# A change to a kernel

A Trainium2 kernel in Tile. Each change is traced through the code before it is run; then its result is given, and at the end why.

## The inputs

The reference program's inputs, by name, type and shape:

~~~text
x: float32 [16, 384, 16, 16]
L0_conv_qk_w: float32 [768, 384]
L0_conv_alpha: float32 [1, 12, 1, 1]
L0_conv_beta: float32 [1, 12, 1, 1]
L0_conv_gamma: float32 [1, 12, 1, 1]
L1_conv_dw_w: float32 [384, 1, 7, 7]
L1_conv_dw_b: float32 [384]
L1_conv_ln_g: float32 [384]
L1_conv_ln_b: float32 [384]
L1_conv_w1: float32 [384, 1536]
L1_conv_b1: float32 [1536]
L1_conv_grn_g: float32 [1536]
L1_conv_grn_b: float32 [1536]
L1_conv_w2: float32 [1536, 384]
L1_conv_b2: float32 [384]
L2_conv_fusion_w: float32 [384, 768]
L2_conv_fusion_b: float32 [384]
L2_conv_ln_w: float32 [384]
L2_conv_ln_b: float32 [384]
L3_conv_bn1_w: float32 [384]
L3_conv_bn1_b: float32 [384]
L3_conv_bn1_m: float32 [384]
L3_conv_bn1_v: float32 [384]
L3_conv_cw1: float32 [384, 384]
L3_conv_cb1: float32 [384]
L3_conv_dw: float32 [384, 1, 3, 3]
L3_conv_db: float32 [384]
L3_conv_bn2_w: float32 [384]
L3_conv_bn2_b: float32 [384]
L3_conv_bn2_m: float32 [384]
L3_conv_bn2_v: float32 [384]
L3_conv_cw2: float32 [384, 384]
L3_conv_cb2: float32 [384]
L3_conv_qkv_w: float32 [1152, 384]
L3_conv_proj_w: float32 [384, 384]
L3_conv_proj_b: float32 [384]
L3_conv_ln_w: float32 [384]
L3_conv_ln_b: float32 [384]
L3_conv_mlp_w1: float32 [384, 1536]
L3_conv_mlp_b1: float32 [1536]
L3_conv_mlp_w2: float32 [1536, 384]
L3_conv_mlp_b2: float32 [384]
~~~

## The kernel

This version passes the check below. Parts that the changes do not touch are left out, as marked.

~~~python
from contextlib import ExitStack
import concourse.bass as bass
import concourse.tile as tile
from concourse import mybir
from concourse.bass import ts
from concourse.masks import make_identity
from concourse._compat import with_exitstack
F32 = mybir.dt.float32
AF = mybir.ActivationFunctionType
ALU = mybir.AluOpType
AX = mybir.AxisListType
PSUM = bass.MemoryType.PSUM
P = 128
C = 384
NC = C // P
NB = 2
NF = 8
HW = 16
S = HW * HW
N = NF * S
HD = 32
NPAIR = C // (2 * HD)
FF = 4 * C
NFC = FF // P
BLK = 512
NBLK = N // BLK
NIP = NBLK
NQC = N // P
FIRST = NBLK * NQC // 2 + 12
TURNS = (
    (0, ((0, 0), (0, 1), (0, 2), (0, 3),)),
    (1, ((0, 0),)),
    (0, ((1, 0),)),
    (1, ((0, 1),)),
    (0, ((1, 1), (1, 3), (1, 2),)),
    (1, ((0, 3), (1, 3), (1, 1), (0, 2), (1, 0), (1, 2),)),
)
AFTER = ('x4', 0, 1)
RANK = {
    "mid": ((-31.5, 12.6, 13.4, 26.4), (47.9, 35.9, 5.0, 27.6)),
    "l1": ((44.4, 45.7, 42.4, 2.5), (44.0, 2.7, 67.3, 28.3)),
    "l3c": ((24.3, 27.1, 86.1, -2.6), (119.2, 77.8, 21.7, 84.0)),
    "conv": 105.6,
}
SLACK = 0.16
JUNK = 2
ADDS = ((4, 4, 4, 4), (4, 4, 4, 4))
XB, YB, SB = 12, 2, 22
TB = BLK // P
RB = 2 * HW
HD3 = 48
MOST = 1e18
NJ = 4
PJ = 2 * HD3
NZ = PJ + 2
_VECS = [
# ... lines 57 to 64 left out
_WIDE = ["L1_b1", "L1_grn_g", "L1_grn_b", "L3_mlp_b1"]
_COL, _NCOL = {}, 0
# ... lines 67 to 73 left out
    def __init__(self, tc, engine):
        self.tc, self.engine, self.last = tc, engine, None
    def __getattr__(self, name):
        make = getattr(self.engine, name)
        def pinned(*args, **kw):
            self.last = self.tc.keep_in_program_order(make(*args, **kw))
            return self.last
        return pinned
LAG = {"PE": 0.2, "ACT": 0.14, "DVE": 0.12}
class Op:
    def __init__(self, engine, length, after=(), takes=(), gives=(), makes=None, lag=None, table=None):
        self.engine, self.length, self.after = engine, length, after
        self.lag = LAG.get(engine, 0.0) if lag is None else lag
        self.takes, self.gives, self.makes, self.table = takes, gives, makes, table
        self.ready = None
class Plan:
    def __init__(self, room):
        self.room = {tag: [0.0] * n for tag, n in room.items()}
        self.free_at = {e: 0.0 for e in ("PE", "ACT", "DVE", "SP")}
        self.made, self.table = {}, None
    def start(self, op):
        at = self.free_at.get(op.engine, 0.0)
# ... lines 96 to 109 left out
        at = self.start(op)
# ... lines 111 to 122 left out
        self.table = op.table or self.table
    def level(self, later):
        at = max(self.free_at.values())
        self.free_at = {e: at + later.get(e, 0.0) for e in self.free_at}
    def mark(self, key):
        self.made[key] = Op(None, 0.0, lag=0.0)
        self.made[key].ready = 0.0
    def step(self, task):
        if task.head is None or self.start(task.head) is None:
            return False
        self.run(task.head)
        task.advance()
        return True
    def holds(self, task, tag):
        return task.head is not None and not any(t == tag for t, _ in task.head.takes)
    def all(self, tasks, slack):
        while True:
            starts = []
            for t in tasks:
                at = None if t.head is None else self.start(t.head)
                if at is not None:
                    starts.append((at, t.rank, t))
            if not starts:
                assert all(t.head is None for t in tasks), [t.name for t in tasks if t.head]
                return
            first = min(starts, key=lambda s: s[:2])[0] + slack
            self.step(min((s for s in starts if s[0] <= first), key=lambda s: (s[1], s[0]))[2])
class Task:
    def __init__(self, name, rank, ops):
        self.name, self.rank, self.ops = name, rank, ops
        self.head = next(ops, None)
    def advance(self):
        self.head = next(self.ops, None)
def channel_means(dve, pool, X, cols, b):
    parts = pool.tile([P, NC, NBLK], F32, tag="parts", name=f"parts_{b}")
    gm = pool.tile([P, NC], F32, tag="gm", name=f"gm_{b}")
    def part(n):
        dve.tensor_reduce(parts[:, :, n], X[b][n], AX.X, ALU.add)
    def whole():
        dve.tensor_reduce(gm, parts, AX.X, ALU.add)
        dve.scalar_tensor_tensor(gm, gm, -1.0 / N, cols("gamma"), ALU.mult, ALU.mult)
    return gm, [*(lambda n=n: part(n) for n in range(NBLK)), whole]
def attention_general(tc, X, L0, block, col, cols, ident, first_loads):
    nc = tc.nc
    with ExitStack() as actx:
        wqp = actx.enter_context(tc.tile_pool(name="wqp", bufs=1))
        wqk_sb = wqp.tile([P, NC, 2, C], F32, name="wqk_sb")
        first_loads(wqk_sb)
        vp = actx.enter_context(tc.tile_pool(name="vp", bufs=NQC))
        qkp = actx.enter_context(tc.tile_pool(name="qkp", bufs=2))
        ep = actx.enter_context(tc.tile_pool(name="ep", bufs=2))
        np_ = actx.enter_context(tc.tile_pool(name="np", bufs=4))
        sp = actx.enter_context(tc.tile_pool(name="sp", bufs=2))
        ps1 = actx.enter_context(tc.tile_pool(name="ps1", bufs=2, space=PSUM))
        ps2 = actx.enter_context(tc.tile_pool(name="ps2", bufs=2, space=PSUM))
        psa = actx.enter_context(tc.tile_pool(name="psa", bufs=2, space=PSUM))
        def bank(name):
            return ps1.tile([P, BLK], F32, tag="bank", name=name)
        for b in range(NB):
            V = []
            for t in range(NQC):
# ... lines 184 to 188 left out
                v = vp.tile([P, NPAIR, 3, HD], F32, tag="v", name=f"v_{b}_{t}")
# ... lines 190 to 200 left out
            for pr in range(NPAIR):
                g, half = pr // 2, pr % 2
                q = qkp.tile([P, N], F32, tag="q", name=f"q_{b}_{pr}")
                k = qkp.tile([P, N], F32, tag="k", name=f"k_{b}_{pr}")
                for n in range(NBLK):
                    pp = bank(f"qk_{b}_{pr}_{n}")
                    for w in range(2):
                        for c in range(NC):
                            nc.tensor.matmul(
                                pp[ts(w, 2 * HD), :],
                                wqk_sb[:, c, w, ts(pr, 2 * HD)],
                                X[b][n][:, c, :],
# ... lines 213 to 228 left out
                mx = sp.tile([P, 2 * NQC, NBLK], F32, tag="mx", name=f"mx_{b}_{pr}")
# ... lines 230 to 240 left out
                nm = sp.tile([P, 2 * NQC], F32, tag="nm", name=f"nm_{b}_{pr}")
# ... lines 242 to 244 left out
                nmT = sp.tile([2 * NQC, P], F32, tag="nmT", name=f"nmT_{b}_{pr}")
# ... lines 246 to 253 left out
                for n in range(NBLK):
                    av = psa.tile([P, BLK], F32, tag="av", name=f"av_{b}_{pr}_{n}")
                    for t in range(NQC):
                        st = ps2.tile([P, 2, BLK], F32, tag="st", name=f"st_{b}_{pr}_{n}_{t}")
# ... lines 258 to 266 left out
                        e = ep.tile([P, 2, BLK], F32, tag="e", name=f"e_{b}_{pr}_{n}_{t}")
# ... lines 268 to 276 left out
                    if half == 0:
                        va[n] = np_.tile([P, BLK], F32, tag="va", name=f"va_{b}_{g}_{n}")
                        dn[n] = np_.tile([P, BLK], F32, tag="dn", name=f"dn_{b}_{g}_{n}")
# ... lines 280 to 283 left out
                    if half == 1:
                        xg = np_.tile([P, BLK], F32, tag="xg", name=f"xg_{b}_{g}_{n}", bufs=1)
# ... lines 286 to 292 left out
                        nc.vector.reciprocal(dn[n], dn[n])
                        nc.vector.tensor_tensor(va[n], va[n], dn[n], ALU.mult)
                        nc.vector.scalar_tensor_tensor(
                            L0[b][n][:, g, :], va[n], col("beta", g), xg, ALU.mult, ALU.add
                        )
def attention(tc, X, L0, block, small, col, cols, ident, ones, load_qk, banks, fill, bound):
    nc = tc.nc
    pe, act, dve = (InOrder(tc, e) for e in (nc.tensor, nc.scalar, nc.vector))
    units = [(b, g) for b in range(NB) for g in range(NC)]
    with ExitStack() as actx:
        pool = lambda name, bufs, **kw: actx.enter_context(tc.tile_pool(name=name, bufs=bufs, **kw))
        wqk_sb = pool("wqp", 1).tile([P, NC, 2, C], F32, name="wqk_sb")
        load_qk(wqk_sb)
        ep = pool("ep", 8)
        sp = pool("sp", 4)
        op = pool("op", 2)
        pst = pool("pst", 3, space=PSUM)
        pacc = pool("pacc", 1, space=PSUM)
        def bank2(name):
            return pst.tile([P, 2, BLK], F32, tag="st", name=name)
        banks.append(lambda name: bank2(name)[:, 0, :])
        fill(-1)
        def projections(b, g):
            made = {w: [None] * NBLK for w in "qkv"}
            u = b * NC + g
            def qk(j, n):
                w = "qk"[j]
                pp = bank2(f"p{w}_{u}_{n}")
                for c in range(NC):
                    pe.matmul(
                        pp[:, 0, :],
                        wqk_sb[:, c, j, ts(g, P)],
                        X[b][n][:, c, :],
                        start=(c == 0),
                        stop=(c == NC - 1),
                    )
                o = made[w][n] = small(f"{w}_{u}_{n}")
                (act.copy if j == 0 else dve.tensor_copy)(o, pp[:, 0, :])
                return 2.7 - 0.6 * j
            def values(n):
                pp = bank2(f"pv_{u}_{n}")
                for t in range(TB):
                    pe.transpose(pp[:, 0, ts(t, P)], X[b][n][:, g, ts(t, P)], ident)
                o = made["v"][n] = small(f"v_{u}_{n}")
                act.copy(o, pp[:, 0, :])
                return 0.5
            step = lambda f, *a: lambda: f(*a)
            early = [step(qk, 1, 0), step(qk, 0, 0), step(values, 0)]
            early += [step(qk, 1, 1), step(qk, 1, 2), step(values, 1)]
            early += [step(qk, 1, 3), step(values, 2), step(values, 3)]
            late = [step(qk, 0, n) for n in range(1, NBLK)]
            return made, early, late
        due = {}
        def unit(u, made, gm):
# ... lines 347 to 350 left out
            def scores(n, t):
                es = []
                for i in range(2):
                    es.append(ep.tile([P, 2, BLK], F32, tag="e", name=f"e_{u}_{n}_{t}_{i}"))
# ... lines 355 to 367 left out
            def weighted(n, t, es):
                if t == 0:
                    acc["av"] = pacc.tile([P, BLK], F32, tag="av", name=f"av_{u}_{n}")
# ... lines 371 to 379 left out
                for i in range(2):
                    if at == 0:
                        sums[i] = es[i]
                    elif at == 1:
                        s = sp.tile([P, 2, BLK], F32, tag="s", name=f"s_{u}_{n}_{t}_{i}")
# ... lines 385 to 399 left out
                if t == NQC - 1:
                    va = op.tile([P, BLK], F32, tag="va", name=f"va_{u}_{n}")
                    act.activation(va, acc["av"], AF.Copy, scale=1.0)
                    xg = op.tile([P, BLK], F32, tag="xg", name=f"xg_{u}_{n}")
# ... lines 404 to 407 left out
            def weights(n, t, summed, at):
                if t == adds[n] - 1 and at.start == 0:
                    acc["dn"] = pacc.tile([P, BLK], F32, tag="dn", name=f"dn_{u}_{n}")
                for h in range(4):
                    pe.matmul(
                        acc["dn"][HD * h : HD * (h + 1), at],
                        ones[:, :HD],
                        summed[h // 2][:, h % 2, at],
                        start=(t == adds[n] - 1 and at.start == 0),
                        stop=(t == NQC - 1),
                    )
            def finish(n, va, xg):
# ... lines 420 to 422 left out
                r = op.tile([P, BLK], F32, tag="r", name=f"r_{u}_{n}")
                act.activation(r, acc["dn"], AF.Identity, accum_out=bound[:, 0, k : k + 1])
                def invert(i):
                    dve.reciprocal(r[:, ts(i, P)], r[:, ts(i, P)])
                def scale():
                    junk = op.tile([P, BLK], F32, tag="junk", name=f"junk_{u}_{n}", bufs=1)
                    act.activation(junk, r, AF.Identity, accum_out=bound[:, 1, k : k + 1])
                    dve.tensor_tensor(va, va, r, ALU.mult)
                def put():
                    dve.scalar_tensor_tensor(
                        L0[b][n][:, g, :], va, col("beta", g), xg, ALU.mult, ALU.add
                    )
# ... lines 435 to 439 left out
        for b, (_, steps) in enumerate(means):
            for i, s in enumerate(steps):
                due[b * NC * NBLK * NQC - 36 * b + 3 * i] = [s]
        made, early, late_steps = projections(*units[0])
        for s in early:
            s()
        before = None
        for u, (b, g) in enumerate(units):
# ... lines 448 to 452 left out
            for n in range(NBLK):
                for t in range(NQC):
# ... lines 455 to 459 left out
                    if t in (0, 4, 8) and steps:
                        added = steps.pop(0)()
                    fill((u * NBLK + n) * NQC + t, added)
            assert not steps
        before()
        while due:
# ... lines 466 to 469 left out
def conv_seq_kernel(
    ctx: ExitStack,
    tc: tile.TileContext,
    x: bass.AP,
    wqk: bass.AP,
    vecs: bass.AP,
    w1: bass.AP,
    w2: bass.AP,
    fusion_wT: bass.AP,
    cw1T: bass.AP,
# ... lines 480 to 487 left out
):
    nc = tc.nc
    fast = unsafe is not None
    const = ctx.enter_context(tc.tile_pool(name="const", bufs=1))
    blocks = ctx.enter_context(tc.tile_pool(name="blocks", bufs=XB))
    def block(name, tag="x"):
        return blocks.tile([P, NC, BLK], F32, tag=tag, name=name, bufs=XB if tag == "x" else YB)
    X = {b: [block(f"x_{b}_{n}") for n in range(NBLK)] for b in range(NB)}
    vec = const.tile([P, _NCOL], F32, name="vec")
    mk = const.tile([P, NZ + PJ], F32, name="mk")
    def load_x(b, n):
        nc.sync.dma_start(X[b][n], x[:, b, ts(n, BLK)].rearrange("(c p) n -> p c n", p=P))
    def load_qk(t, groups=range(NC)):
        for g in groups:
            for j in range(2):
                nc.sync.dma_start(
                    t[:, :, j, ts(g, P)], wqk[:, j, ts(g, P)].rearrange("(c p) o -> p c o", p=P)
                )
    def first_loads(t):
        load_qk(t, [0])
        for n in range(NBLK):
            load_x(0, n)
        load_qk(t, range(1, NC))
        nc.sync.dma_start(mk, masks)
        for n in range(NBLK):
            load_x(1, n)
    nc.scalar.dma_start(vec, vecs)
    ident = const.tile([P, P], F32, name="ident")
    make_identity(nc, ident)
    ones = const.tile([P, P], F32, name="ones")
    nc.vector.memset(ones, 1.0)
    def col(name, c, k=0):
        at, n = _COL[name]
        return vec[:, at + c * n + k : at + c * n + k + 1]
    def cols(name, n=NC):
        at, _ = _COL[name]
        return vec[:, at : at + n]
    def constant(value, name):
        t = const.tile([P, 1], F32, name=name)
        nc.vector.memset(t, value)
        return t
    eps6, eps5 = constant(1e-6, "eps6"), constant(1e-5, "eps5")
    minus1, half1 = constant(-1.0, "minus1"), constant(0.5, "half1")
    bn = []
    for k, bias in (("L3_bn1_", None), ("L3_bn2_", "L3_db")):
        sc = const.tile([P, NC], F32, name=f"sc_{k}")
        sh = const.tile([P, NC], F32, name=f"sh_{k}")
# ... lines 535 to 545 left out
    dw3 = const.tile([P, NC, 9], F32, name="dw3")
# ... lines 547 to 552 left out
    fb = const.tile([P, NC], F32, name="fb")
    cb1 = const.tile([P, NC], F32, name="cb1")
    bound = const.tile([P, 2, NB * NC * NBLK], F32, name="bound")
    pe, act, dve = (InOrder(tc, e) for e in (nc.tensor, nc.scalar, nc.vector))
    banks = []
    pools = {}
    def open_pool(name, bufs, **kw):
        pools[name] = ctx.enter_context(tc.tile_pool(name=name, bufs=bufs, **kw))
    def small(name):
        return pools["s"].tile([P, BLK], F32, tag="s", name=name)
    def mm(name):
        return banks[-1](name)
    def load(pool, name, src, shape, pn=P):
        t = pools[pool].tile([P, *shape], F32, tag=pool, name=name)
        nc.sync.dma_start(t[:pn], src.rearrange("(k p) o -> p k o", p=pn))
        return t
    def vector(n, **kw):
        return Op("DVE", 0.07 + 0.00104 * n, **kw)
    def fused(n, **kw):
        return Op("DVE", 0.13 + 0.00104 * n, **kw)
    def scalar(n, columns=0, **kw):
        return Op("ACT", 0.04 + 0.00086 * n + 0.1 * columns, **kw)
    def tensor(n, **kw):
        return Op("PE", 0.00168 * n, **kw)
    plan = Plan({"s": SB, "mm": 8, "x": XB - 2 * NBLK, "y": YB, "wa": NC, "wb": NC})
    L0 = {b: [None] * NBLK for b in range(NB)}
    Y, W = {}, {}
    FG = FF // NC
    NG = FG // P
    def weights(pool, w, k, first):
        yield Op("SP", 2.5, takes=[(pool, 1)], makes=(pool, first, k), lag=0.0 if pool == "wa" and first + k == 0 else 3.0)
        W[pool, first, k] = (
            load(pool, f"{pool}_{first}_{k}", w[:, ts(k, FG)], (NC, FG))
            if pool == "wa"
            else load(pool, f"{pool}_{first}_{k}", w[ts(k, FG), :], (NG, C))
        )
    def middle_weights():
# ... lines 590 to 597 left out
        for k in range(3):
            yield Op("SP", 2.0, makes=("qkv", k), lag=3.0)
            W["qkv"].append(load("wm", f"qkv_{k}", qkv_wT[:, ts(k, C)], (NC, C)))
        yield Op("SP", 2.0, makes="pw", lag=3.0)
        W["pw"] = load("wp", "pw", proj_wT, (NJ, C), pn=PJ)
    def fusion_bias():
        yield tensor(NC, takes=[("mm", 1)])
        pm = mm("pm")
        pe.matmul(pm[:, :NC], ones, cols("L2_fusion_b"), start=True, stop=True)
        fm = pools["tiny"].tile([P, 1], F32, tag="fm1", name="fm1")
        yield vector(NC, gives=[("mm", 1)])
        dve.tensor_reduce(fm, pm[:, :NC], AX.X, ALU.add)
        yield vector(NC)
        dve.scalar_tensor_tensor(
            fb, fm.to_broadcast([P, NC]), -1.0 / C, cols("L2_fusion_b"), ALU.mult, ALU.add
        )
    def prepare():
        for k in range(2):
            fw = pools["tiny"].tile([P, NC], F32, tag="fm", name=f"fm_{k}")
# ... lines 617 to 635 left out
        yield vector(NC, gives=[("mm", 1)])
# ... lines 637 to 641 left out
    def safety():
        yield vector(2 * NB * NC * NBLK, after=[("hid", 0, 1, 0)])
        top = pools["tiny"].tile([P, 1], F32, tag="top", name="top")
        dve.tensor_reduce(top, bound, AX.XY, ALU.max)
        yield tensor(P, takes=[("mm", 1)])
        pt = mm("pt")
        pe.transpose(pt[:1, :P], top, ident)
        yield vector(P, gives=[("mm", 1)])
        flag = pools["tiny"].tile([1, 1], F32, tag="flag", name="flag")
# ... lines 651 to 654 left out
        dve.tensor_copy(unsafe, flag)
    def depthwise(y, src, weight, bias, taps, last, **kw):
        r = taps // 2
        s3, y3 = (t.rearrange("p (h w) -> p h w", w=RB) for t in (src, y))
        prev = scalar(BLK, 2, **kw)
        yield prev
        act.activation(y, src, AF.Identity, scale=weight(r * taps + r), bias=bias)
# ... lines 662 to 679 left out
    def together(*parts):
        parts = [[next(p), p] for p in parts]
        while parts:
            for p in list(parts):
                yield p[0]
                p[0] = next(p[1], None)
                if p[0] is None:
                    parts.remove(p)
    def convolutions():
        todo = [[(0, 0, 0), (0, 1, 0)], [(0, 0, 1), (0, 0, 2)], [(0, 1, 1), (0, 1, 2)]]
        todo += [[(b, i, c) for c in range(NC)] for b in range(NB) for i in range(NBLK)][YB:]
        for chunks in todo:
            for b, i, c in chunks:
                if c == 0:
                    tag = "y" if b == 0 or i < YB else "x"
                    after = [] if tag == "y" else [AFTER]
                    yield Op(None, 0.0, after=after, takes=[(tag, 1)], lag=0.0)
                    Y[b, i] = block(f"y_{b}_{i}", tag)
            yield from together(
                *(
                    depthwise(
                        Y[b, i][:, c, :],
                        L0[b][i][:, c, :],
                        lambda k, c=c: col("L1_dw_w", c, k),
                        col("L1_dw_b", c),
                        7,
                        ("y", b, i, c),
                        after=[("l0", b, i, c)],
                    )
                    for b, i, c in chunks
                )
            )
    def paired(t):
        return t.rearrange("p (s f) -> p s f", f=2)
    def wide(t):
        return t.unsqueeze(1).to_broadcast([P, NC, BLK])
# ... lines 716 to 723 left out
        m = tensor(BLK, after=[a], takes=[("mm", 1)])
        yield m
        su = mm(f"su_{name}")
        pe.matmul(su, ones, s[0], start=True, stop=True)
# ... lines 728 to 731 left out
    def scaled(d, eps, name, after, s=None):
# ... lines 733 to 744 left out
        m = tensor(BLK, after=[a], takes=[("mm", 1)])
        yield m
        sv = mm(f"sv_{name}")
        pe.matmul(sv, ones, s[0], start=True, stop=True)
# ... lines 749 to 758 left out
    def affine(d, w, b, after):
        made = []
        for c in range(NC):
            made.append(scalar(BLK, 2, after=[after]))
            yield made[c]
            act.activation(
                d[:, c, :], d[:, c, :], AF.Identity, scale=col(w, c), bias=col(b, c)
            )
        return made
    def hidden(d, first, bias, name, after, turn, done, last, extra=None):
        hid, made = [], []
        for f in range(NFC):
# ... lines 771 to 796 left out
        return hid, made
    def second(hid, first, name, ready, last, before=None):
        po = []
        for f in range(NFC):
# ... lines 801 to 820 left out
    def layer1(b, i):
        n = f"l1_{b}_{i}"
        at, before, last = turns[b, i, 0]
# ... lines 824 to 827 left out
        gx = pools["tiny"].tile([P, 2, NFC], F32, tag="gx", name=f"gx_{n}")
        squares = []
        def norms(f, h):
            for k in range(2):
                sq = Op("ACT", 0.43 + 0.13 * (k == 0))
                yield sq
                junk = pools["tiny"].tile([P, S], F32, tag="junk", name=f"junk_{n}_{f}_{k}", bufs=JUNK)
                act.activation(
                    junk, paired(h)[:, :, k], AF.Square, accum_out=gx[:, k, f : f + 1]
                )
            squares.append(sq)
        hid, _ = yield from hidden(
            y, at, "L1_b1", n, ds, before, ("hid", b, i, 0), last, norms
        )
# ... lines 842 to 846 left out
        gs = pools["tiny"].tile([P, 2], F32, tag="gs", name=f"gs_{n}")
        dve.tensor_reduce(gs, gx, AX.X, ALU.add)
        m = tensor(120, after=[a], takes=[("mm", 1)])
# ... lines 850 to 854 left out
        gm = pools["tiny"].tile([P, 2], F32, tag="gmean", name=f"gmean_{n}")
# ... lines 856 to 887 left out
    def centred_later(n, b, i):
        a = Op(None, 0.0, after=[("y", b, i, c) for c in range(NC)], lag=0.0)
        yield a
        return (yield from centred(Y[b, i], Y[b, i], n, [a]))
    def sobel(xv, t, ex, ey, after):
        rows = lambda t: t.rearrange("p c (h w) -> p (c h) w", w=RB)
        xs, tr = rows(xv), rows(t)
# ... lines 895 to 941 left out
        xv = L0[b][i]
# ... lines 943 to 975 left out
    def layer3a(b, i):
# ... lines 977 to 982 left out
            m = tensor(NC * BLK, after=[a], takes=[("mm", 1)])
# ... lines 984 to 1010 left out
        for c in range(NC):
# ... lines 1012 to 1027 left out
            dve.scalar_tensor_tensor(xv, pd, col("L3_cb2", c), xv, ALU.add, ALU.add)
    def phi(o, t, s, pn, m):
        s = s[:pn, : t.shape[-1]]
        a = scalar(t.shape[-1], 1, after=[m], gives=[("mm", 1)])
        yield a
        act.activation(s, t, AF.Square, bias=minus1[:pn])
        a = scalar(t.shape[-1], 1, after=[a], table="exp")
        yield a
        act.activation(o, s, AF.Exp, scale=-0.5, bias=half1[:pn])
        return a
    def layer3b(b, i):
        n = f"l3b_{b}_{i}"
        xv = L0[b][i]
# ... lines 1041 to 1044 left out
        kvs, sums = [], []
        for k in range(2):
            kps, vts, waits = [], [], []
            for half in range(2):
# ... lines 1049 to 1054 left out
                    made.append(tensor(NC * C, after=[a], takes=[("mm", 1)]))
# ... lines 1056 to 1078 left out
                waits += [e, c]
            m = tensor(8 * 101, after=waits, takes=[("mm", 1)])
            yield m
            pkv = mm(f"pkv_{n}_{k}").rearrange("p (j e) -> p j e", j=NJ)
            for j in range(NJ):
                for half in range(2):
                    pe.matmul(
                        pkv[:PJ, j, :NZ],
                        kps[half][:, ts(j, PJ)],
                        vts[half][:, j, :NZ],
                        start=(half == 0),
                        stop=(half == 1),
                    )
            sums.append(vector(NJ * NZ, after=[m], gives=[("mm", 1)]))
            yield sums[-1]
            kv = small(f"kv_{n}_{k}").rearrange("p (j e) -> p j e", j=NJ)
            nc.gpsimd.memset(kv[:PJ, :, NZ:], 0.0)
            dve.tensor_tensor(
                kv[:PJ, :, :NZ],
                pkv[:PJ, :, :NZ],
                mk[:PJ, :NZ].unsqueeze(1).to_broadcast([PJ, NJ, NZ]),
                ALU.mult,
            )
            kvs.append(kv)
        qp, queries = [], []
        for j in range(NJ):
            m = tensor(NC * BLK, takes=[("mm", 1)])
            yield m
            pq = mm(f"pq_{n}_{j}")
            for c in range(NC):
                pe.matmul(
                    pq[:PJ],
                    W["qkv"][0][:, c, ts(j, PJ)],
                    xv[:, c, :],
                    start=(c == 0),
                    stop=(c == NC - 1),
                )
            qp.append(small(f"qp_{n}_{j}"))
            queries.append((yield from phi(qp[j][:PJ], pq[:PJ], qp[j], PJ, m)))
        m = tensor(2 * 300, after=[*sums, *queries], takes=[("mm", 1)])
        yield m
        pz = mm(f"pz_{n}")
        for k in range(2):
            for j in range(NJ):
                pe.matmul(
                    paired(pz[ts(j, HD), :])[:, :, k],
                    kvs[k][:PJ, j, PJ:],
                    paired(qp[j])[:PJ, :, k],
                    start=True,
                    stop=True,
                )
        a = scalar(BLK, 1, after=[m], gives=[("mm", 1)])
        yield a
        z = small(f"z_{n}")
        act.activation(z, pz, AF.Identity, bias=eps6)
        a = Op("DVE", 3.27, after=[a])
        yield a
        dve.reciprocal(z, z)
        m = tensor(600, after=[a], takes=[("mm", NJ)])
        yield m
        zb = [mm(f"zb_{n}_{j}") for j in range(NJ)]
        for j in range(NJ):
            pe.matmul(zb[j][:PJ], mk[ts(j, HD), NZ:], z[ts(j, HD), :], start=True, stop=True)
        ao = []
        for j in range(NJ):
            a = scalar(BLK, after=[m], gives=[("mm", 1)])
            yield a
            zs = small(f"zs_{n}_{j}")
            act.copy(zs[:PJ], zb[j][:PJ])
            p = tensor(2 * 260, takes=[("mm", 1)])
            yield p
            pn = mm(f"pn_{n}_{j}")
            for k in range(2):
                pe.matmul(
                    paired(pn[:PJ])[:, :, k],
                    kvs[k][:PJ, j, :PJ],
                    paired(qp[j])[:PJ, :, k],
                    start=True,
                    stop=True,
                )
            a = vector(BLK, after=[a, p], gives=[("mm", 1)])
            yield a
            dve.tensor_tensor(qp[j][:PJ], pn[:PJ], zs[:PJ], ALU.mult)
            ao.append(a)
        for c in range(NC):
            m = tensor(
                NJ * BLK, after=ao, takes=[("mm", 1)], gives=[("s", 9)] if c == NC - 1 else []
            )
            yield m
            pp = mm(f"pp_{n}_{c}")
            for j in range(NJ):
                pe.matmul(
                    pp, W["pw"][:PJ, j, ts(c, P)], qp[j][:PJ], start=(j == 0), stop=(j == NJ - 1)
                )
            yield fused(
                BLK, after=[m], gives=[("mm", 1)], makes=("x4", b, i) if c == NC - 1 else None
            )
            xc = xv[:, c, :]
# ... lines 1177 to 1185 left out
        at, before, last = turns[b, i, 1]
# ... lines 1187 to 1204 left out
    turns, before = {}, None
    for at, (k, group) in enumerate(TURNS):
        for b, i in group:
            turns[b, i, k] = (at, before, (b, i) == group[-1])
            before = ("hid", b, i, k)
    bias = Task("bias", 0, fusion_bias())
    conv = Task("conv", RANK["conv"], convolutions())
    def rank(kind, b, i):
        return RANK[kind][b][i]
    def chain(*parts):
        for p in parts:
            yield from p
    tasks = []
    for b in range(NB):
# ... lines 1219 to 1223 left out
    if fast:
        open_pool("s", SB)
        open_pool("tiny", 2)
        room = 0.0
        def fill(t, added=0.0):
            nonlocal room
            if t < 0:
                while plan.step(bias):
                    pass
                return
            if t % NQC == 9 and t > NQC:
                u, i = divmod(t // NQC - 1, NBLK)
                plan.mark(("l0", u // NC, i, u % NC))
            room = min(3.0, room + 2.2 + added - 2.28 * (t % 4 != 1) - 0.8 * (2 < t % NQC < 9))
            if NC * NBLK * NQC - 36 < t <= NC * NBLK * NQC - 21 and t % 3 == 0:
                room -= 1.7
            if ("y", 0, 0, NC - 1) in plan.made and t % 4 == 1 and plan.holds(lead, "wa"):
                room -= lead.head.length if lead.head.engine == "DVE" else 0.0
                plan.step(lead)
            while t >= FIRST and room > 0 and ("y", 0, YB - 1, NC - 1) not in plan.made:
                if not plan.step(conv):
                    break
                room -= 0.56
        attention(
            tc, X, L0, block, small, col, cols, ident, ones, first_loads, banks, fill, bound
        )
    else:
        attention_general(tc, X, L0, block, col, cols, ident, first_loads)
        open_pool("s", SB)
        open_pool("tiny", 2)
    open_pool("wa", NC, reuse_waits="tile")
    open_pool("wb", NC, reuse_waits="tile")
    open_pool("wm", 7, reuse_waits="tile")
    open_pool("wp", 1, reuse_waits="tile")
    open_pool("mm", 8, space=PSUM, reuse_waits="tile")
    banks[:] = [lambda name: pools["mm"].tile([P, BLK], F32, tag="mm", name=name)]
# ... lines 1260 to 1267 left out
    mlps = [(w1, w2), (mlp_w1, mlp_w2)]
    def mlp_weights(pool, which):
        return Task(
            f"{pool}_{which[0]}",
            0,
            chain(
                *(
                    weights(pool, mlps[TURNS[s][0]][pool == "wb"], k, s)
                    for s in which
                    for k in range(NC)
                )
            ),
        )
# ... lines 1281 to 1286 left out
_OUT = ((NB, NIP, C, BLK), "float32")
def _layout(i):
    import numpy as np
    def rows(v):
        return np.ascontiguousarray(v)
    a = {}
    x = np.asarray(i["x"]).reshape(NB, NIP, 2, C, HW, HW)
    a["x"] = rows(x.transpose(3, 0, 1, 4, 5, 2)).reshape(C, NB, N)
    a["wqk"] = rows(np.asarray(i["L0_conv_qk_w"]).T).reshape(C, 2, C)
    def perch(name):
        v = np.asarray(i[name])
        if name in ("L0_conv_alpha", "L0_conv_beta", "L0_conv_gamma"):
            v = np.repeat(v.reshape(-1), HD)
        v = v.reshape(-1, P, v.size // (NFC * P if v.size == FF else C))
        return v.transpose(1, 0, 2).reshape(P, -1)
# ... lines 1302 to 1309 left out
    a["w2"] = rows(i["L1_conv_w2"])
    a["fusion_wT"] = rows(np.asarray(i["L2_conv_fusion_w"]).T)
    a["cw1T"] = rows(np.asarray(i["L3_conv_cw1"]).T)
    a["cw2T"] = rows(np.asarray(i["L3_conv_cw2"]).T)
    a["qkv_wT"] = rows(np.asarray(i["L3_conv_qkv_w"]).T)
    a["proj_wT"] = rows(np.asarray(i["L3_conv_proj_w"]).T)
    a["mlp_w1"] = rows(i["L3_conv_mlp_w1"])
    a["mlp_w2"] = rows(i["L3_conv_mlp_w2"])
    heads = np.kron(np.eye(2, dtype=np.float32), np.ones((HD3, 1), np.float32))
    a["masks"] = np.zeros((P, NZ + PJ), np.float32)
    a["masks"][:PJ, :NZ] = np.concatenate([heads @ heads.T, heads], axis=1)
    for j in range(NJ):
        a["masks"][HD * j : HD * j + 2, NZ:] = heads.T
    return a
def kernel(**inputs):
    import numpy as np
    import concourse.bacc as bacc
    from concourse.bass_utils import run_bass_kernel_spmd
    nc = bacc.Bacc("TRN2", target_bir_lowering=False, num_devices=1)
    arrays, args = {}, []
    for name, a in _layout(inputs).items():
        arrays[f"in_{name}_dram"] = a
        args.append(
            nc.dram_tensor(
                f"in_{name}_dram", a.shape, mybir.dt.from_np(a.dtype), kind="ExternalInput"
            ).ap()
        )
    shape, dtype = _OUT
    args.append(
        nc.dram_tensor(
            "out_0_dram", shape, mybir.dt.from_np(np.dtype(dtype)), kind="ExternalOutput"
        ).ap()
    )
    with tile.TileContext(nc) as tc:
        with tc.tile_pool(name="choice", bufs=1) as pool:
            unsafe = pool.tile([1, 1], mybir.dt.int32, name="unsafe")
            conv_seq_kernel(tc, *args, unsafe)
            taken = nc.values_load(unsafe[:1, :1], min_val=0, max_val=1)
            with tc.If(taken > 0):
                conv_seq_kernel(tc, *args, None)
    r = run_bass_kernel_spmd(nc, [arrays], core_ids=[0])
    got = np.asarray(r.results[0]["out_0_dram"])
    got = got.reshape(NB, NIP, C, HW, HW, 2).transpose(0, 1, 5, 2, 3, 4)
    return np.ascontiguousarray(got).reshape(NB * NF, C, HW, HW)
~~~

## The check

Each version is built for the chip and then run in the instruction-level simulator with its race detector on. The run must end, and the outputs must be finite and agree with the reference within bounds. A version can fail by a data race, a semaphore race, a deadlock, NaN or inf, wrong values, a read of memory that it has not written, or a refusal by the build. The simulator fills memory that was never written with NaN and refuses most reads of bytes that still belong to an earlier tile. Tile gives a tile its slot at its first write; tiles of one tag take their slots in the order in which the code first writes them, while other ready work may be reordered; a deadlock over slots is found when the kernel is built.

## Change 1, to the kernel above

~~~diff
--- before.py
+++ after.py
@@ -26,23 +26,17 @@
 NBLK = N // BLK
 NIP = NBLK
 NQC = N // P
+SLOTS = ((0, 4, 8), (0, 4), (0, 4), (0,))
 FIRST = NBLK * NQC // 2 + 12
 TURNS = (
-    (0, ((0, 0), (0, 1), (0, 2), (0, 3),)),
-    (1, ((0, 0),)),
-    (0, ((1, 0),)),
-    (1, ((0, 1),)),
-    (0, ((1, 1), (1, 3), (1, 2),)),
-    (1, ((0, 3), (1, 3), (1, 1), (0, 2), (1, 0), (1, 2),)),
+    (0, ((0, 0), (0, 1), (0, 2), (0, 3))),
+    (1, ((0, 0), (0, 1), (0, 2), (0, 3))),
+    (0, ((1, 0), (1, 1), (1, 2), (1, 3))),
+    (1, ((1, 0), (1, 1), (1, 2), (1, 3))),
 )
-AFTER = ('x4', 0, 1)
-RANK = {
-    "mid": ((-31.5, 12.6, 13.4, 26.4), (47.9, 35.9, 5.0, 27.6)),
-    "l1": ((44.4, 45.7, 42.4, 2.5), (44.0, 2.7, 67.3, 28.3)),
-    "l3c": ((24.3, 27.1, 86.1, -2.6), (119.2, 77.8, 21.7, 84.0)),
-    "conv": 105.6,
-}
-SLACK = 0.16
+AFTER = ("x4", 0, NBLK - 1)
+RANK = {"mid": 10, "l1": 20, "l3c": 30, "conv": 90}
+SLACK = 0.2
 JUNK = 2
 ADDS = ((4, 4, 4, 4), (4, 4, 4, 4))
 XB, YB, SB = 12, 2, 22
@@ -52,7 +46,8 @@
 MOST = 1e18
 NJ = 4
 PJ = 2 * HD3
-NZ = PJ + 2
+NZ = PJ + 2 * NJ
+MK = PJ + NJ * 2 * NJ
 _VECS = [
     ("alpha", 1), ("beta", 1), ("gamma", 1),
     ("L1_dw_w", 49), ("L1_dw_b", 1), ("L1_ln_g", 1), ("L1_ln_b", 1), ("L1_b2", 1),
@@ -166,7 +161,7 @@
     nc = tc.nc
     with ExitStack() as actx:
         wqp = actx.enter_context(tc.tile_pool(name="wqp", bufs=1))
-        wqk_sb = wqp.tile([P, NC, 2, C], F32, name="wqk_sb")
+        wqk_sb = wqp.tile([P, NC, 2, NC, P], F32, name="wqk_sb")
         first_loads(wqk_sb)
         vp = actx.enter_context(tc.tile_pool(name="vp", bufs=NQC))
         qkp = actx.enter_context(tc.tile_pool(name="qkp", bufs=2))
@@ -208,7 +203,7 @@
                         for c in range(NC):
                             nc.tensor.matmul(
                                 pp[ts(w, 2 * HD), :],
-                                wqk_sb[:, c, w, ts(pr, 2 * HD)],
+                                wqk_sb[:, g, w, c, ts(half, 2 * HD)],
                                 X[b][n][:, c, :],
                                 start=(c == 0),
                                 stop=(c == NC - 1),
@@ -295,13 +290,13 @@
                         nc.vector.scalar_tensor_tensor(
                             L0[b][n][:, g, :], va[n], col("beta", g), xg, ALU.mult, ALU.add
                         )
-def attention(tc, X, L0, block, small, col, cols, ident, ones, load_qk, banks, fill, bound):
+def attention(tc, X, xt, L0, block, small, col, cols, ones, load_qk, banks, fill, bound):
     nc = tc.nc
     pe, act, dve = (InOrder(tc, e) for e in (nc.tensor, nc.scalar, nc.vector))
     units = [(b, g) for b in range(NB) for g in range(NC)]
     with ExitStack() as actx:
         pool = lambda name, bufs, **kw: actx.enter_context(tc.tile_pool(name=name, bufs=bufs, **kw))
-        wqk_sb = pool("wqp", 1).tile([P, NC, 2, C], F32, name="wqk_sb")
+        wqk_sb = pool("wqp", 1).tile([P, NC, 2, NC, P], F32, name="wqk_sb")
         load_qk(wqk_sb)
         ep = pool("ep", 8)
         sp = pool("sp", 4)
@@ -321,7 +316,7 @@
                 for c in range(NC):
                     pe.matmul(
                         pp[:, 0, :],
-                        wqk_sb[:, c, j, ts(g, P)],
+                        wqk_sb[:, g, j, c, :],
                         X[b][n][:, c, :],
                         start=(c == 0),
                         stop=(c == NC - 1),
@@ -330,16 +325,13 @@
                 (act.copy if j == 0 else dve.tensor_copy)(o, pp[:, 0, :])
                 return 2.7 - 0.6 * j
             def values(n):
-                pp = bank2(f"pv_{u}_{n}")
-                for t in range(TB):
-                    pe.transpose(pp[:, 0, ts(t, P)], X[b][n][:, g, ts(t, P)], ident)
                 o = made["v"][n] = small(f"v_{u}_{n}")
-                act.copy(o, pp[:, 0, :])
-                return 0.5
+                nc.sync.dma_start(o, xt[b, g, n])
+            def key(n):
+                values(n)
+                return qk(1, n)
             step = lambda f, *a: lambda: f(*a)
-            early = [step(qk, 1, 0), step(qk, 0, 0), step(values, 0)]
-            early += [step(qk, 1, 1), step(qk, 1, 2), step(values, 1)]
-            early += [step(qk, 1, 3), step(values, 2), step(values, 3)]
+            early = [step(key, 0), step(qk, 0, 0)] + [step(key, n) for n in range(1, NBLK)]
             late = [step(qk, 0, n) for n in range(1, NBLK)]
             return made, early, late
         due = {}
@@ -457,8 +449,8 @@
                     if before:
                         before()
                     before = lambda f=weighted, a=(n, t, es): f(*a)
-                    if t in (0, 4, 8) and steps:
-                        added = steps.pop(0)()
+                    if t in SLOTS[n]:
+                        added = steps.pop(0)() if steps else 0.0
                     fill((u * NBLK + n) * NQC + t, added)
             assert not steps
         before()
@@ -471,6 +463,7 @@
     ctx: ExitStack,
     tc: tile.TileContext,
     x: bass.AP,
+    xt: bass.AP,
     wqk: bass.AP,
     vecs: bass.AP,
     w1: bass.AP,
@@ -494,15 +487,12 @@
         return blocks.tile([P, NC, BLK], F32, tag=tag, name=name, bufs=XB if tag == "x" else YB)
     X = {b: [block(f"x_{b}_{n}") for n in range(NBLK)] for b in range(NB)}
     vec = const.tile([P, _NCOL], F32, name="vec")
-    mk = const.tile([P, NZ + PJ], F32, name="mk")
+    mk = const.tile([P, MK + C], F32, name="mk")
     def load_x(b, n):
-        nc.sync.dma_start(X[b][n], x[:, b, ts(n, BLK)].rearrange("(c p) n -> p c n", p=P))
+        nc.sync.dma_start(X[b][n], x[b, n])
     def load_qk(t, groups=range(NC)):
         for g in groups:
-            for j in range(2):
-                nc.sync.dma_start(
-                    t[:, :, j, ts(g, P)], wqk[:, j, ts(g, P)].rearrange("(c p) o -> p c o", p=P)
-                )
+            nc.sync.dma_start(t[:, g], wqk[g])
     def first_loads(t):
         load_qk(t, [0])
         for n in range(NBLK):
@@ -599,7 +589,7 @@
             yield Op("SP", 2.0, makes=("qkv", k), lag=3.0)
             W["qkv"].append(load("wm", f"qkv_{k}", qkv_wT[:, ts(k, C)], (NC, C)))
         yield Op("SP", 2.0, makes="pw", lag=3.0)
-        W["pw"] = load("wp", "pw", proj_wT, (NJ, C), pn=PJ)
+        W["pw"] = load("wp", "pw", proj_wT, (NC, C))
     def fusion_bias():
         yield tensor(NC, takes=[("mm", 1)])
         pm = mm("pm")
@@ -1089,86 +1079,116 @@
                         start=(half == 0),
                         stop=(half == 1),
                     )
-            sums.append(vector(NJ * NZ, after=[m], gives=[("mm", 1)]))
+            sums.append(vector(NJ * NZ + 70, after=[m], gives=[("mm", 1)]))
             yield sums[-1]
             kv = small(f"kv_{n}_{k}").rearrange("p (j e) -> p j e", j=NJ)
             nc.gpsimd.memset(kv[:PJ, :, NZ:], 0.0)
             dve.tensor_tensor(
-                kv[:PJ, :, :NZ],
-                pkv[:PJ, :, :NZ],
-                mk[:PJ, :NZ].unsqueeze(1).to_broadcast([PJ, NJ, NZ]),
+                kv[:PJ, :, :PJ],
+                pkv[:PJ, :, :PJ],
+                mk[:PJ, :PJ].unsqueeze(1).to_broadcast([PJ, NJ, PJ]),
+                ALU.mult,
+            )
+            dve.tensor_tensor(
+                kv[:PJ, :, PJ:NZ],
+                pkv[:PJ, :, PJ:NZ],
+                mk[:PJ, PJ:MK].rearrange("p (j e) -> p j e", j=NJ),
                 ALU.mult,
             )
             kvs.append(kv)
         qp, queries = [], []
-        for j in range(NJ):
+        for c in range(NC):
             m = tensor(NC * BLK, takes=[("mm", 1)])
             yield m
-            pq = mm(f"pq_{n}_{j}")
-            for c in range(NC):
+            pq = mm(f"pq_{n}_{c}")
+            for k in range(NC):
                 pe.matmul(
-                    pq[:PJ],
-                    W["qkv"][0][:, c, ts(j, PJ)],
-                    xv[:, c, :],
-                    start=(c == 0),
-                    stop=(c == NC - 1),
-                )
-            qp.append(small(f"qp_{n}_{j}"))
-            queries.append((yield from phi(qp[j][:PJ], pq[:PJ], qp[j], PJ, m)))
-        m = tensor(2 * 300, after=[*sums, *queries], takes=[("mm", 1)])
+                    pq,
+                    W["qkv"][0][:, k, ts(c, P)],
+                    xv[:, k, :],
+                    start=(k == 0),
+                    stop=(k == NC - 1),
+                )
+            a = scalar(BLK, 1, after=[m], gives=[("mm", 1)])
+            yield a
+            qp.append(small(f"qp_{n}_{c}"))
+            act.activation(qp[c], pq, AF.Square, bias=minus1)
+            if c == 0:
+                rest = small(f"qp_{n}_{NC}")
+            for o, rows in ((qp[c], slice(PJ)), (rest[ts(c, HD)], slice(PJ, P))):
+                e = scalar(BLK, 1, after=[a], table="exp")
+                yield e
+                act.activation(
+                    o[rows] if rows.start is None else o,
+                    qp[c][rows],
+                    AF.Exp,
+                    scale=-0.5,
+                    bias=half1[rows],
+                )
+                queries.append(e)
+        qp.append(rest)
+        m = tensor(NJ * 2 * 130, after=[*sums, *queries], takes=[("mm", 1)])
         yield m
-        pz = mm(f"pz_{n}")
-        for k in range(2):
-            for j in range(NJ):
+        pz = mm(f"pz_{n}")[:, :S]
+        for j in range(NJ):
+            for r in range(4):
                 pe.matmul(
-                    paired(pz[ts(j, HD), :])[:, :, k],
-                    kvs[k][:PJ, j, PJ:],
-                    paired(qp[j])[:PJ, :, k],
-                    start=True,
-                    stop=True,
-                )
-        a = scalar(BLK, 1, after=[m], gives=[("mm", 1)])
-        yield a
-        z = small(f"z_{n}")
+                    pz[ts(r, HD)],
+                    kvs[r % 2][:PJ, j, PJ:],
+                    paired(qp[j])[:PJ, :, r % 2],
+                    start=(j == 0),
+                    stop=(j == NJ - 1),
+                )
+        a = scalar(S, 1, after=[m], gives=[("mm", 1)])
+        yield a
+        z = small(f"z_{n}")[:, :S]
         act.activation(z, pz, AF.Identity, bias=eps6)
-        a = Op("DVE", 3.27, after=[a])
+        a = Op("DVE", 1.65, after=[a])
         yield a
         dve.reciprocal(z, z)
-        m = tensor(600, after=[a], takes=[("mm", NJ)])
+        m = tensor(600, after=[a], takes=[("mm", NC)])
         yield m
-        zb = [mm(f"zb_{n}_{j}") for j in range(NJ)]
-        for j in range(NJ):
-            pe.matmul(zb[j][:PJ], mk[ts(j, HD), NZ:], z[ts(j, HD), :], start=True, stop=True)
+        zb = [mm(f"zb_{n}_{c}") for c in range(NC)]
+        for c, r in ((0, 0), (1, 1), (2, 2), (0, 1), (1, 2), (2, 3)):
+            pe.matmul(
+                paired(zb[c])[:, :, r % 2],
+                mk[ts(r, HD), MK + c * P : MK + (c + 1) * P],
+                z[ts(r, HD)],
+                start=True,
+                stop=True,
+            )
         ao = []
-        for j in range(NJ):
+        for c in range(NC):
             a = scalar(BLK, after=[m], gives=[("mm", 1)])
             yield a
-            zs = small(f"zs_{n}_{j}")
-            act.copy(zs[:PJ], zb[j][:PJ])
+            zs = small(f"zs_{n}_{c}")
+            act.copy(zs, zb[c])
             p = tensor(2 * 260, takes=[("mm", 1)])
             yield p
-            pn = mm(f"pn_{n}_{j}")
+            pn = mm(f"pn_{n}_{c}")
             for k in range(2):
-                pe.matmul(
-                    paired(pn[:PJ])[:, :, k],
-                    kvs[k][:PJ, j, :PJ],
-                    paired(qp[j])[:PJ, :, k],
-                    start=True,
-                    stop=True,
-                )
+                for r in range(4):
+                    j, at = (c, r) if r < NC else (NC, c)
+                    pe.matmul(
+                        paired(pn[ts(r, HD)])[:, :, k],
+                        kvs[k][:PJ, j, ts(at, HD)],
+                        paired(qp[j])[:PJ, :, k],
+                        start=True,
+                        stop=True,
+                    )
             a = vector(BLK, after=[a, p], gives=[("mm", 1)])
             yield a
-            dve.tensor_tensor(qp[j][:PJ], pn[:PJ], zs[:PJ], ALU.mult)
+            dve.tensor_tensor(qp[c], pn, zs, ALU.mult)
             ao.append(a)
         for c in range(NC):
             m = tensor(
-                NJ * BLK, after=ao, takes=[("mm", 1)], gives=[("s", 9)] if c == NC - 1 else []
+                NC * BLK, after=ao, takes=[("mm", 1)], gives=[("s", 9)] if c == NC - 1 else []
             )
             yield m
             pp = mm(f"pp_{n}_{c}")
-            for j in range(NJ):
+            for k in range(NC):
                 pe.matmul(
-                    pp, W["pw"][:PJ, j, ts(c, P)], qp[j][:PJ], start=(j == 0), stop=(j == NJ - 1)
+                    pp, W["pw"][:, k, ts(c, P)], qp[k], start=(k == 0), stop=(k == NC - 1)
                 )
             yield fused(
                 BLK, after=[m], gives=[("mm", 1)], makes=("x4", b, i) if c == NC - 1 else None
@@ -1210,7 +1230,7 @@
     bias = Task("bias", 0, fusion_bias())
     conv = Task("conv", RANK["conv"], convolutions())
     def rank(kind, b, i):
-        return RANK[kind][b][i]
+        return RANK.get((kind, b, i), RANK[kind])
     def chain(*parts):
         for p in parts:
             yield from p
@@ -1245,7 +1265,7 @@
                     break
                 room -= 0.56
         attention(
-            tc, X, L0, block, small, col, cols, ident, ones, first_loads, banks, fill, bound
+            tc, X, xt, L0, block, small, col, cols, ones, first_loads, banks, fill, bound
         )
     else:
         attention_general(tc, X, L0, block, col, cols, ident, first_loads)
@@ -1290,9 +1310,13 @@
     def rows(v):
         return np.ascontiguousarray(v)
     a = {}
-    x = np.asarray(i["x"]).reshape(NB, NIP, 2, C, HW, HW)
-    a["x"] = rows(x.transpose(3, 0, 1, 4, 5, 2)).reshape(C, NB, N)
-    a["wqk"] = rows(np.asarray(i["L0_conv_qk_w"]).T).reshape(C, 2, C)
+    x = np.asarray(i["x"]).reshape(NB, NIP, 2, NC, P, HW, HW)
+    x = x.transpose(0, 1, 4, 3, 5, 6, 2).reshape(NB, NBLK, P, NC, BLK)
+    a["x"] = rows(x)
+    x = x.reshape(NB, NBLK, P, NC, TB, P).transpose(0, 3, 1, 5, 4, 2)
+    a["xt"] = rows(x).reshape(NB, NC, NBLK, P, BLK)
+    w = np.asarray(i["L0_conv_qk_w"]).reshape(2, NC, P, NC, P)
+    a["wqk"] = rows(w.transpose(1, 4, 0, 3, 2))
     def perch(name):
         v = np.asarray(i[name])
         if name in ("L0_conv_alpha", "L0_conv_beta", "L0_conv_gamma"):
@@ -1311,15 +1335,21 @@
     a["fusion_wT"] = rows(np.asarray(i["L2_conv_fusion_w"]).T)
     a["cw1T"] = rows(np.asarray(i["L3_conv_cw1"]).T)
     a["cw2T"] = rows(np.asarray(i["L3_conv_cw2"]).T)
-    a["qkv_wT"] = rows(np.asarray(i["L3_conv_qkv_w"]).T)
-    a["proj_wT"] = rows(np.asarray(i["L3_conv_proj_w"]).T)
+    order = np.concatenate(
+        [np.r_[c * PJ : (c + 1) * PJ, NC * PJ + c * HD : NC * PJ + (c + 1) * HD] for c in range(NC)]
+    )
+    a["qkv_wT"] = rows(np.asarray(i["L3_conv_qkv_w"])[[*order, *range(C, 3 * C)]].T)
+    a["proj_wT"] = rows(np.asarray(i["L3_conv_proj_w"]).T[order])
     a["mlp_w1"] = rows(i["L3_conv_mlp_w1"])
     a["mlp_w2"] = rows(i["L3_conv_mlp_w2"])
     heads = np.kron(np.eye(2, dtype=np.float32), np.ones((HD3, 1), np.float32))
-    a["masks"] = np.zeros((P, NZ + PJ), np.float32)
-    a["masks"][:PJ, :NZ] = np.concatenate([heads @ heads.T, heads], axis=1)
+    own = np.zeros((PJ, NJ, NJ, 2), np.float32)
     for j in range(NJ):
-        a["masks"][HD * j : HD * j + 2, NZ:] = heads.T
+        own[:, j, j] = heads
+    a["masks"] = np.zeros((P, MK + C), np.float32)
+    a["masks"][:PJ, :MK] = np.concatenate([heads @ heads.T, own.reshape(PJ, -1)], axis=1)
+    for r in range(4):
+        a["masks"][HD * r + order // HD3, MK + np.arange(C)] = 1.0
     return a
 def kernel(**inputs):
     import numpy as np
~~~

### Trace

1. Hunks in order.
- Constants: `SLOTS` is new, `TURNS` has four groups, `AFTER` becomes `("x4", 0, NBLK - 1)`, `RANK` is scalar, `NZ` = 96+8 = 104, `MK` = 96+32 = 128.
- `wqk_sb`, in both attentions, becomes [P, g, j, c, P]; both matmul slices change.
- `attention` loses `ident` and gains `xt`. `values` becomes a DMA into an "s" tile; the early list shortens.
- The step loop pops by `SLOTS[n]`.
- `conv_seq_kernel` takes `xt`; `mk` becomes [P, 512]; `load_x` and `load_qk` index pre-blocked inputs.
- `pw` becomes 3 chunks of 128 rows.
- `layer3b`: masks, queries in 3 chunks plus `rest`, `pz`, `z`, `zb`, `pn`, projection.
- `rank`, the `attention` call, `_layout`.

2. Input `x`. The old block was `x[:, b, ts(n, BLK)]` with channel c*128+p, and n ran over NIP with (h, w, f) inside: 16\*16\*2 = 512. The new axes (NB, NIP, P, NC, HW, HW, 2) reshape to (NB, NBLK, P, NC, BLK). `x[b, n]` is [128, 3, 512], the shape and order of `X[b][n]`. Same values.

3. Input `wqk`. `reshape(2, NC, P, NC, P)` is (j, g, o, c, p); `transpose(1, 4, 0, 3, 2)` is (g, p, j, c, o). `t[:, g]` is [P, 2, 3, 128], equal to `wqk[g]`. The matmul reads `wqk_sb[:, g, j, c, :]`, contraction p, output o. In the general path pr = 2g+half, so the old `ts(pr, 64)` is offset half*64 within g, which is `ts(half, 2 * HD)`. `first_loads` loads group 0, then 1 and 2, all before use. Closed.

4. Is `xt` the transpose that the removed code produced? The old tile held [token, t*128+channel] for block g. The new axes (NB, NC, NBLK, token, TB, channel) reshape to [P, 512] with column t*128+channel. Identical. The dictionary order x, xt, wqk matches the signature, and both definition and call of `attention` drop `ident` at the same place. Whether a left-out line of `attention` still names `ident` is not visible; no guess is made. `safety` takes `ident` from the outer function, where it is still built.

5. Step counts. Early: key 0, q 0, keys 1 to 3 = 5; late 3; total 8. `SLOTS` holds 3+2+2+1 = 8. The old counts were 9+3 = 12 against 4\*3 = 12, so the list was fully consumed there also. If late comes first, q 1..3 are made at n=0, t=0,4,8, ahead of n=1; the next unit's five follow by n=3, t=0. The joining lines are left out. In the last unit `if steps else 0.0` guards the empty list. `key` returns `qk`'s number, so `added` stays numeric.

6. "s" slots during attention. A unit holds 4 q, 4 k, 4 v = 12; the next unit's early part adds 9, total 21 of 22. Next come q 1..3 of unit 1: two of the three need releases. They are popped after `before()` has run the last `weighted` of unit 0, so their releases precede them in program order. The v DMA on SP may wait for a slot, but its freeing needs only PE, ACT and DVE work on data already loaded. At the first trip v_0 sits behind the x loads on SP, which wait for nothing from it. No cycle. Tile adds the wait from that DMA to the PE reads.

7. Schedule tables. Turn 0 is all l1 of b=0, turn 1 all l3 of b=0, then b=1. y(0,2) needs a y slot, freed by layer 1 of b=0. y(1,2) uses tag "x" after x4(0,3), which precedes the last block of turn 1, and its own use is turn 2. The `before` chain follows the same order, so no circular need is printed. `safety` waits on ("hid",0,1,0), in turn 0. `RANK.get((kind, b, i), RANK[kind])` yields 10, 20 or 30. The weight-task lines at 1281 on are left out.

8. Space, as the total is near the limit. `mk` goes from 776 bytes, padded to 800, to 2048 bytes, +1248. After attention: wa 3\*6144 = 18432, wb 18432, wm 7\*4608 = 32256, wp 6144 before and 4608 now. That phase was 75264 and is 73728, so with `mk` the peak falls by 288. Attention's printed pools are 9216+32768+16384+14336 = 72704; with +1248 that is 73952, below the old 75264. No new space limit is met.

9. `mk` against `masks`: 128+384 = 512 columns on both sides. `own[:, j, j] = heads` puts pair j's two heads at j*8+2j. `mk[:PJ, PJ:MK]` is 32 columns, viewed [96, 4, 8], matching `kv[:PJ, :, PJ:NZ]`. Columns 104..127 get the gpsimd memset into SBUF, legal for that engine. `pkv` columns 96..103 need ones in `vts` up to the new `NZ`; its filling lines are left out, while the printed matmul already reads `:NZ`.

10. Queries. `order` gives chunk c as channels 96c..96c+95 followed by 288+32c..+31. Thus rows 0..95 of `qp[c]` are pair c, and rows 96..127 are a third of pair 3. The two Exps write `qp[c][:96]` in place and `rest[32c:32c+32]` from rows 96..127. After c = 0, 1, 2 `rest` has rows 0..95 written, exactly what `[:PJ]` reads. Biases `half1[rows]` exist on all 128 partitions. Starts are 0, 32, 64 and 96. The unread Square rows in `qp[c]` are later overwritten whole.

11. `pz`. For j=0, r=0..3: `start=True`, then j=1, 2 and 3 accumulate. Four groups are open in one bank. Does one start erase another? Their outputs are 32 partitions at 0, 32, 64, 96; the Trainium skill's PSUM page says groups in different quadrants of one bank are independent. Each r has its own quadrant, so j=1 adds correctly. Row 2j+h is head 2j+h; rows 8..31 are 0, become 1e-6, then 1e6, finite. All 128 rows of `z` are defined.

12. `zb`. Pairs (0,0),(1,1),(2,2),(0,1),(1,2),(2,3) give each bank parities 0 and 1: bank 1 takes r=1 and r=2, bank 2 takes r=2 and r=3. Each mask row selects `order // HD3`, rows 8..31 are zero. Row tiles differ within a bank, and the Trainium skill's PSUM page warns that such writes can collide if simultaneous. (0,1) follows (1,1) on row tile 1, itself after (0,0). (1,2) follows (2,2) on row tile 2, itself after (1,1). (2,3) starts after (1,2), hence after (2,2) has left row tile 2. The TensorE page states that matmuls start and end in program order, so the two writers of each bank are separated by a full stream. The second start clears only bits, not the first parity's data.

13. `pn` and projection. r<3 uses kv pair c, columns 32r; r=3 uses pair 3, columns 32c, with `rest`. Rows match `order`. Overwriting `qp[c]` after `pn` c harms no later read, since only `rest` is shared. `proj_wT` rows carry the same permutation, so 3 chunks of K=128 sum all 384 channels.

14. Slot balance: apart from the tiles in `kps` and `vts`, "s" uses kv 2, qp 3, rest, z, zs 3 = 10 tiles, before 2+4+1+4 = 11. `rest` takes its slot at its first Exp. "mm": `zb` takes 3 and three copies give 3; each `pq` and `pn` returns one. No excess.

15. Weighing. No printed line yields a fault. Residual doubts are the unseen `vts` fill, a possible hidden use of `ident`, and the unseen weight-turn lists. The riskiest new access is `zb`'s two row tiles per bank, closed by the pair order in `for c, r in (...)`. The forecast is a pass.

Verdict before the run: it passes the check (chance of passing: 77 in 100).

### Result

The version failed with a data race.

~~~text
PsumBankConflict: PSUM bank conflict (core 0): PE WRITE(zb_l3b_0_0_0_9542) and the earlier PE WRITE(zb_l3b_0_0_0_9542) both use PSUM bank 5, partitions 0-31, and nothing orders them: the earlier instruction is PE instruction #4721 and engine PE is only synchronized with PE instructions through #4717. PSUM collision: two Tensor Engine matmuls from different row tiles (stationary operands at SBUF partitions 0 and 32, tiling mode 32x128) write the same PSUM bank quadrant (partitions 0-127 and 0-127) without ordering. The PE array runs different row tiles of one tiling mode concurrently; on trn2 this is NRT error 1004 (PSUM_COLLISION) at 4 or more fp32 columns per matmul and silently wrong sums at 1-2 columns.
Prior Instruction I-9545 :  PE Matmult wait:S[DVE_49]>=1355 out=[dt.float32@zb_l3b_0_0_0_9542_set:[[512, 128], [2, 256]]] in=[dt.float32@z_l3b_0_0_9533_set:[[512, 32], [1, 256]], dt.float32@mk_74_set+128:[[512, 32], [1, 128]]] start_tensor_calc=True stop_tensor_calc=True tile_size=(32, 128) tile_position=(0, 0) 
Current Instruction I-9548 :  PE Matmult out=[dt.float32@zb_l3b_0_0_0_9542_set+1:[[512, 128], [2, 256]]] in=[dt.float32@z_l3b_0_0_9533_set+16384:[[512, 32], [1, 256]], dt.float32@mk_74_set+16512:[[512, 32], [1, 128]]] start_tensor_calc=True stop_tensor_calc=True tile_size=(32, 128) tile_position=(32, 0)  update:S[PE_49]+=7
~~~

## Trying a fix

The earlier write, I-9545 (PE #4721), is pair (0, 0) of `for c, r in (...)`: `mk` and `z` rows 0-31, parity 0 of `zb[0]`. The current write, I-9548, is pair (0, 1): rows 32-63, parity 1, output offset +1, same bank 5. PE is synchronized only through #4717, so queue order leaves the two row tiles concurrent; step 12 took that order for separation. The change's `z[ts(r, HD)]` with two values of r per `zb[c]` set it off; `zb[1]` and `zb[2]` repeat the slip. A repair must feed each bank from one row tile. After the 256-column reciprocal, copying the odd parity beside the even one, on the even parity's partitions, supplies that and keeps three banks and three full copies; separate banks would split those copies.

~~~diff
--- before.py
+++ after.py
@@ -1142,20 +1142,26 @@
         a = scalar(S, 1, after=[m], gives=[("mm", 1)])
         yield a
-        z = small(f"z_{n}")[:, :S]
-        act.activation(z, pz, AF.Identity, bias=eps6)
+        z = small(f"z_{n}")
+        act.activation(z[:, :S], pz, AF.Identity, bias=eps6)
         a = Op("DVE", 1.65, after=[a])
         yield a
-        dve.reciprocal(z, z)
-        m = tensor(600, after=[a], takes=[("mm", NC)])
+        dve.reciprocal(z[:, :S], z[:, :S])
+        moved = []
+        for r in (0, 2):
+            moved.append(scalar(S, after=[a]))
+            yield moved[-1]
+            act.copy(z[ts(r, HD), S:], z[ts(r + 1, HD), :S])
+        m = tensor(600, after=moved, takes=[("mm", NC)])
         yield m
         zb = [mm(f"zb_{n}_{c}") for c in range(NC)]
-        for c, r in ((0, 0), (1, 1), (2, 2), (0, 1), (1, 2), (2, 3)):
-            pe.matmul(
-                paired(zb[c])[:, :, r % 2],
-                mk[ts(r, HD), MK + c * P : MK + (c + 1) * P],
-                z[ts(r, HD)],
-                start=True,
-                stop=True,
-            )
+        for k in range(2):
+            for c, r in ((0, 0), (1, 2), (2, 0)):
+                pe.matmul(
+                    paired(zb[c])[:, :, k],
+                    mk[ts(r, HD), MK + c * P : MK + (c + 1) * P],
+                    z[ts(r, HD), ts(k, S)],
+                    start=True,
+                    stop=True,
+                )
         ao = []
         for c in range(NC):
~~~

`zb[0]` and `zb[2]` now take both parities from partitions 0-31, `zb[1]` from 64-95, so no bank sees two row tiles. `z` already owned 512 columns, so space and slot counts stay. The copies shift by one quadrant, as the Exp into `rest` does, and the columns left unwritten are unread. The two added operations alter the plan's order, a small risk; a fault hidden behind the stopped run is the larger one, as in the unseen `vts` lines. Chance of passing: 82 in 100.

The patched version passed the check.

The run confirms that feeding each `zb` bank from one row tile clears the report and that values agree; the patched version was not run on a chip. This cures the fault and keeps the 256-column reciprocal, for two added ACT copies. "A repair must feed each bank from one row tile" is too strong: a real wait would do. "As the Exp into `rest` does": that shifts one to three quadrants.

## Why change 1 failed

The deciding rule stands in the message and the Trainium skill's PSUM page: different row tiles of one tiling mode may not write one bank quadrant unless software synchronizes them. Before the change, each `zb[j]` was written by one matmul from one row tile. A chip may be harmed: the page measures errors for such writes at widths far below these 256 columns, though with two matmuls between the writers it is not run.

The trace in hindsight. Step 12 went wrong. It found the two row tiles per bank and cited the collision warning. It then closed on "the two writers of each bank are separated by a full stream", from matmuls starting and ending in program order. That was assumed to amount to synchronization.

The TensorE page's order goes with concurrent row tiles about 4 ns apart, and its drain of one matmul overlaps the fill of the next. Ordered ends therefore do not show that one writer has left the bank before the next writes. Tile adds nothing beyond queue order between two TensorE accesses to one bank of one tile, so the list, with two row tiles to a bank, needed a wait or an explicit drain and holds neither.

Step 15 repeated the error: "No printed line yields a fault" was false, and the pair order that it named does not close the risk. Step 11's quadrant argument for `pz` holds, and the patched version still rests on it.

To carry over. When small-K matmuls are repacked so that one PSUM bank quadrant gets outputs from operands starting at different 32-partition row groups, look for a real wait between the writers; other matmuls placed between them in program order are not one.
